# A change to a kernel

A Trainium2 kernel in Tile for eight cores. Each change is traced through the code before it is run; then its result is given, and at the end why.

## The inputs

From the reference program:

~~~python
kernel_name = 'mk_recurrent_d2_jaxref_r8_7eacc9'
~~~

The reference program's inputs, by name, type and shape, before any split over the cores:

~~~text
L0_attn_x: bfloat16 [4, 512, 128]
L0_attn_Wq: bfloat16 [128, 128]
L0_attn_Wk: bfloat16 [128, 128]
L0_attn_Wv: bfloat16 [128, 128]
L0_attn_Wo: bfloat16 [128, 128]
L0_attn_bo: bfloat16 [128]
L0_attn_wk_comp: bfloat16 [16]
L0_attn_wv_comp: bfloat16 [16]
L0_attn_pe: bfloat16 [16, 128]
L0_attn_Wg: bfloat16 [128, 3]
L0_attn_bg: bfloat16 [3]
L0_ffn_W1: bfloat16 [8, 128, 512]
L0_ffn_b1: bfloat16 [8, 512]
L0_ffn_W2: bfloat16 [8, 512, 128]
L0_ffn_b2: bfloat16 [8, 128]
L0_ffn_Wr: bfloat16 [128, 8]
L0_ffn_br: bfloat16 [8]
L1_attn_ln_w: bfloat16 [128]
L1_attn_ln_b: bfloat16 [128]
L1_attn_W_qkv: bfloat16 [128, 384]
L1_attn_b_qkv: bfloat16 [384]
L1_attn_W_proj: bfloat16 [128, 128]
L1_attn_b_proj: bfloat16 [128]
L1_ffn_gate_w: bfloat16 [128, 8]
L1_ffn_gate_b: bfloat16 [8]
L1_ffn_w1: bfloat16 [8, 128, 512]
L1_ffn_b1: bfloat16 [8, 512]
L1_ffn_w2: bfloat16 [8, 512, 128]
L1_ffn_b2: bfloat16 [8, 128]
~~~

## The kernel

This version passes the check below. Parts that the changes do not touch are left out, as marked.

~~~python
import contextlib
import functools
import ml_dtypes
import numpy as np
import concourse.bass as bass
import concourse.tile as tile
from concourse import mybir
from concourse.libnrt import (
    PhysicalAddress,
    get_dma_mask_from_physical,
    logical_to_physical_core_id,
)
F32 = mybir.dt.float32
BF = mybir.dt.bfloat16
U32 = mybir.dt.uint32
AF = mybir.ActivationFunctionType
ALU = mybir.AluOpType
AX = mybir.AxisListType
BIG = 1.0e30
SCALE = float(1.0 / np.sqrt(8.0))
EPS = 1e-5
GROUPS = [list(range(8))]
ACT_SET = 6
def input_shard_spec():
    return {"L0_attn_x": (("core_a", "core_b"), None, None)}
def _bf(a):
    return np.ascontiguousarray(a.astype(ml_dtypes.bfloat16))
@functools.cache
def _tables():
# ... lines 30 to 33 left out
    for half in range(2):
        pos = np.concatenate([(1 - half) * 256 + np.arange(256), half * 256 + np.arange(256)])
        ang = pos[:, None].astype(np.float32) * inv[None, :]
        C, S = np.cos(ang), np.sin(ang)
        cs.append(np.concatenate([C.T[f_of_d], S.T[f_of_d]], axis=1))
        r = np.arange(32)[:, None]
        mk = np.zeros((32, 8, 96), np.float32)
        kk = np.arange(64)[None, :]
        n = np.arange(32)[None, :]
        for j in range(8):
            ok = (kk <= r + 32) & (kk > r)
# ... lines 45 to 49 left out
        mask.append(np.tile(mk.reshape(32, 768), (4, 1)))
        stab.append(half * 256 + 32 * np.arange(8)[None, :] + (d % 32)[:, None])
    ang = np.arange(512)[:, None].astype(np.float32) * inv[None, :]
    trig = np.concatenate([np.cos(ang), np.sin(ang)], axis=1).reshape(4, 128, 8).transpose(1, 0, 2)
    ident = np.eye(128, dtype=np.float32)
    rep = np.zeros((128, 128), np.float32)
    for i in range(4):
        for c in range(4):
            rep[32 * i + np.arange(32), 32 * c + np.arange(32)] = -BIG
    A = np.zeros((128, 4, 112), np.float32)
    for i in range(4):
        for j in range(4):
            A[32 * i + 3 * j + 0, j, 0:64] = 1
            A[32 * i + 3 * j + 1, j, 64:96] = 1
            A[32 * i + 3 * j + 2, j, 96:112] = 1
    c4 = np.arange(4)[None, :]
    hm = (((d % 32) // 8)[:, None] == c4).astype(np.float32)
    em = ((d % 32)[:, None] == (8 * c4 + 8) % 32).astype(np.float32)
    fm = (f_of_d[:, None] == c4).astype(np.float32)
    ind = ((d // 16)[:, None] == np.arange(8)[None, :]).astype(np.float32)
    ind16 = (d[:, None] == (d % 16)[None, :]).astype(np.float32)
    com_a = np.concatenate([ident, ind16, hm, fm, ind, trig.reshape(128, 32)], axis=1)
    com_b = np.concatenate([rep, A.reshape(128, 448)], axis=1)
    cneg = np.tile((-1e-30 * (np.arange(8) + 1))[None, :], (128, 1))
    iota8 = np.tile(np.arange(8)[None, :], (128, 1))
    kk16 = np.tile((np.arange(16) % 8)[None, :], (128, 1))
    com_f32 = np.concatenate([cneg, iota8, kk16, hm, em, ident[:, 0:8]], axis=1)
    half_f32 = np.stack([np.concatenate([com_f32, t], axis=1) for t in stab]).astype(np.float32)
    return _bf(np.stack(cs)), _bf(np.stack(mask)), half_f32, _bf(com_a), _bf(com_b)
def _ranks(arm):
    base = arm.logical - arm.logical % 8
    phys = [logical_to_physical_core_id(base + q, arm.node_id_4, trn_type="TRN2") for q in range(8)]
    return arm.logical % 8, phys
def _target(arm, rank):
    me, phys = _ranks(arm)
    pa = PhysicalAddress.from_phys(phys[rank], node_id=arm.node_id_4)
    return dict(
        pid=pa.pnc,
        routing_id=pa.rid,
        dma_engine_mask=get_dma_mask_from_physical(int(arm) % 128, phys[rank]),
    )
def kernel(tc, ins, outs):
# ... lines 92 to 103 left out
    with sb_cm as sb:
        cnt = [0]
        pools = {}
        def T(shape, dt=BF, name=None):
            cnt[0] += 1
            return sb.tile(list(shape), dt, name=f"{name or 't'}_{cnt[0]}")
        def psum(tag):
            def alloc(shape, dt=F32):
                cnt[0] += 1
                return pools[tag].tile(list(shape), dt, name=f"{tag}_{cnt[0]}", tag=tag)
            return alloc
        PS, PF, ACC = psum("ps"), psum("pf"), psum("acc")
        EP, RP, OX, FB = psum("ep"), psum("rp"), psum("ox"), psum("ff")
        def mm(o, l, r, start, stop, chk=False):
            return te.matmul(o, l, r, start=start, stop=stop, skip_group_check=not chk)
        x_in = ins["L0_attn_x"]
# ... lines 120 to 127 left out
        )
        ident = com[:, 0:128]
        ind16 = com[:, 128:256]
        hm = com[:, 256:260]
# ... lines 132 to 142 left out
        cneg, iota8, kk16 = hf[:, 0:8], hf[:, 8:16], hf[:, 16:32]
        hm32, em32, id8, spos = hf[:, 32:36], hf[:, 36:40], hf[:, 40:48], hf[:, 48:56]
        sc.dma_start(out=W3[:, 256:384], in_=ins["L0_attn_Wv"][:, :])
        W1s, W2s = [], []
# ... lines 147 to 149 left out
        def load_w(L, n1, n2):
            for hh in range(2):
                es = slice(4 * hh, 4 * hh + 4)
                nc.sync.dma_start(out=W1s[L][:, es, :], in_=ins[n1][es, :, :].rearrange("e p h -> p e h"))
            for hh in range(2):
                es = slice(4 * hh, 4 * hh + 4)
                nc.sync.dma_start(
                    out=W2s[L][:, es, :, :], in_=ins[n2][es, :, :].rearrange("e (p c) d -> p e c d", c=4)
                )
# ... lines 159 to 209 left out
        b2o = T([128, 128], BF, "b2o")
        onerow = ident[:, 0:1].to_broadcast([128, 128])
        rwp = T([128, 2, 128], BF, "rwp")
        v.memset(rwp[:], 0.0)
# ... lines 214 to 229 left out
        every = nc.dram_tensor("gathered", [1792, 128], BF)
# ... lines 231 to 236 left out
        def rsqrt(var, rows, scale=1.0, bias=EPS, sgn=-0.5, name="rs"):
            l = T([128, rows], F32, name + "l")
            bt = T([128, 1], F32, name + "b")
            v.memset(bt[:], bias)
            sc.activation(l[:], var, AF.Ln, scale=scale, bias=bt[:])
            r = T([128, rows], F32, name)
            sc.activation(r[:], l[:], AF.Exp, scale=sgn)
            return r, l
# ... lines 245 to 250 left out
        bcol = T([128, 2], F32, "bcol")
        bqm = T([128, 4], F32, "bqm")
        x1 = T([128, 2, 128], F32, "x1")
        xnT = T([128, 512], BF, "xnT")
        def l0():
# ... lines 256 to 261 left out
            rstd, _ = rsqrt(mv[:, :, 1], 4, name="rstd0")
            v.tensor_scalar(w3sp[:, :, 0], w3p[:, :, 1], -1.0, None, ALU.mult)
            v.tensor_copy(w3sp[:, :, 1], w3p[:, :, 0])
            wcx = PS([128, 2])
# ... lines 266 to 277 left out
            RT = T([128, 4, 72], BF, "RT")
# ... lines 279 to 285 left out
            for t in range(4):
                te.transpose(xTp[:, 128 * t : 128 * t + 128], xn[:, t, :], ident)
            v.tensor_copy(RT[:, :, 64:72], wblk[:, 1, :].unsqueeze(1).to_broadcast([128, 4, 8]))
            Gp = PS([128, 4, 80])
# ... lines 290 to 296 left out
            G = T([128, 8, 4, 8], BF, "G")
# ... lines 298 to 309 left out
            Up = ACC([128, 4, 32])
            mm(Up[:], W3[:, 128:256], G[:, 0:4, :, :], True, False)
            mm(Up[:], W3s[:, 128:256], G[:, 4:8, :, :], False, True)
            Uq = ACC([128, 4])
            mm(Uq[:], W3[:, 0:128], Gqs[:, 0:4], True, False)
            mm(Uq[:], W3s[:, 0:128], Gqs[:, 4:8], False, True)
            lgp = PF([128, 2, 11])
            for t in range(2):
                mm(lgp[:, t, :], xnT[:, 256 + 128 * t : 384 + 128 * t], Wgr[:], True, False)
                mm(lgp[:, t, :], onerow, rowb[:, 0:11], False, True)
            kp = PS([128, 512])
            mm(kp[:], W3[:, 128:256], xnT[:], True, True)
# ... lines 322 to 336 left out
            kcs = T([128, 48], BF, "kcs")
            v.tensor_scalar(kcs[:, 0:32], ckf[:], pecs[:], None, ALU.add)
            qsb = T([128, 1], BF, "qsb")
            v.tensor_copy(qsb[:], qsum[:])
# ... lines 341 to 353 left out
            qT = T([128, 256], BF, "qT")
            v.tensor_tensor(qT[:], q12[:, 0, :], q12[:, 1, :], ALU.add)
            qk_s = T([128, 2, 512], BF, "k12")
            pos = T([128, 2, 8], F32, "pos")
            v.scalar_tensor_tensor(
# ... lines 359 to 362 left out
                ALU.mult,
                ALU.add,
            )
            v.tensor_tensor(qk_s[:, 0, :], kps[:, 0, :], Ct, ALU.mult)
            v.tensor_tensor(qk_s[:, 1, :], kps[:, 1, :], St, ALU.mult)
            kT = T([128, 512], BF, "kT")
            v.tensor_tensor(kT[:], qk_s[:, 0, :], qk_s[:, 1, :], ALU.add)
            kall = T([128, 8, 112], BF, "kall")
            hT = T([128, 8, 4, 256], BF, "hT0")
# ... lines 372 to 377 left out
            for i in range(2):
                idx = g.value_load(ix8[0:1, i : i + 1], min_val=0, max_val=31)
                cols.append((idx * 16 + (1 - half) * 256) % 512)
            g.tensor_scalar(qbd[:, :, 3, :], qv, hm32[:, 3:4], None, ALU.mult)
            for i in range(2):
                g.tensor_copy(
# ... lines 384 to 402 left out
            g.memset(wpad[:], 0.0)
            def ups(*chunks, on="A", pool=None):
                for ch in chunks:
                    e, c2 = divmod(ch, 2)
                    hp = (pool or PF)([128, 2, 256])
                    fold = ch < 8
                    for k in range(2):
                        c = 2 * c2 + k
                        if fold:
                            mm(
                                hp[:, k, :], b1v[:, :, c], ident[:, e : e + 1].to_broadcast([128, 256]),
                                True, False,
                            )
                        mm(hp[:, k, :], w1v[:, e, :, c], xnT[:, 256:512], not fold, True)
# ... lines 417 to 420 left out
                    for k in range(2):
                        bias = b1f[:, e, 2 * c2 + k : 2 * c2 + k + 1]
                        if on == "A":
                            sc.activation(ho[:, k, :], hp[:, k, :], AF.Relu, bias=bias)
                        else:
                            v.tensor_scalar(ho[:, k, :], hp[:, k, :], bias, 0.0, ALU.add, ALU.max)
            sc.activation(kall[:, :, 64:96], kcs[:, 0:32].unsqueeze(1).to_broadcast([128, 8, 32]), AF.Copy)
            ups(0, 1)
            for c in range(1, 3):
                sc.activation(qbd[:, :, c, :], qv, AF.Copy, scale=hm32[:, c : c + 1])
            v.tensor_tensor(
                msk2[:, :, 96:112],
# ... lines 433 to 437 left out
            v.tensor_copy(kall[:, :, 32:64], kT[:, 256:512].rearrange("p (j k) -> p j k", j=8))
            v.tensor_scalar(qbd[:, :, 0, :], qv, hm32[:, 0:1], None, ALU.mult)
            def down(t, eh, pool):
                yp = pool([128, 4, 128])
# ... lines 442 to 458 left out
            def vproj0(hh):
                vp = ACC([64, 4, 128])
                for k in range(4):
                    j = 4 * hh + k
                    mm(vp[:, k, :], xnT[:, 224 + 32 * j : 288 + 32 * j], W3[:, 256:384], True, True)
                sc.activation(
                    Vw[:, 4 * hh : 4 * hh + 4, :, 0:8],
                    vp[:].rearrange("p j (h d) -> p j h d", h=16),
                    AF.Copy,
                )
# ... lines 469 to 471 left out
            def rows(t):
                rps[t] = [PS([128, 4, 112]) for _ in range(4)]
                for i, P in enumerate(G4):
                    mm(rps[t][i][:], rep[P, :], msk2[P, 4 * t : 4 * t + 4, :], True, False)
                for k in range(4):
                    j = 4 * t + k
                    for i, P in enumerate(G4):
                        mm(
                            rps[t][i][:, k, :],
                            qbd[P, j].rearrange("p c q -> p (c q)"),
                            kall[P, j, :],
                            False,
                            k == 3,
                        )
            def rmax(t, i):
                v.tensor_reduce(
                    R4[t][:, i, :, :],
                    rps[t][i][:].rearrange("p j (s k) -> p j s k", k=16),
                    AX.X,
                    ALU.max,
                )
            def mneg(t):
                R = R4[t]
# ... lines 495 to 506 left out
            def ntr(t):
                nTp = ACC([128, 128], BF)
                te.transpose(nTp[:], negm0[t][:].rearrange("p i r -> p (i r)"), ident)
                return nTp
            def ncopy(nTp):
                nT = T([128, 128], BF, "nT")
                v.tensor_copy(nT[:], nTp[:])
                return nT
            def l0_sc(t, nT):
                tps = [PS([112, 4, 128]) for _ in range(4)]
                for k in range(4):
                    j = 4 * t + k
                    for i, P in enumerate(G4):
                        mm(tps[i][:, k, :], Aseg[P, k, :], nT[P, :], k == 0, False)
                    for i, P in enumerate(G4):
                        mm(tps[i][:, k, :], msk2[P, j, :], rep[P, :], False, False)
                    for i, P in enumerate(G4):
                        mm(
                            tps[i][:, k, :],
                            kall[P, j, :],
                            qbd[P, j].rearrange("p c q -> p (c q)"),
                            False,
                            k == 3,
                        )
                return tps
            def l0_exp(t, tps):
                PT = T([112, 4, 4, 4, 32], BF, "PT")
                for i in range(4):
                    sc.activation(
                        PT[:, i, :, :, :].rearrange("p c j q -> p j c q"),
                        tps[i][:].rearrange("p j (c q) -> p j c q", c=4),
                        AF.Exp,
                        scale=SCALE,
                    )
                return PT
# ... lines 542 to 571 left out
            def l0_norm(t, ow, ocs):
                den = T([128, 3, 16], F32, "den")
                ocv = ocs[:].rearrange("p h (s k) -> p s h k", s=2)
                v.tensor_scalar(den[:, 0:2, :], ocv[:, :, :, 8], 1e-30, None, ALU.max)
                v.tensor_scalar(den[:, 2, :], ow[:, :, 8], 1e-30, None, ALU.max)
                v.reciprocal(den[:], den[:])
                v.tensor_tensor(
# ... lines 579 to 591 left out
            def l0_add(o3):
                o01 = T([128, 128], BF, "o01")
                fl = o3[:].rearrange("p s h d -> p s (h d)")
                v.tensor_tensor(o01[:], fl[:, 0], fl[:, 1], ALU.add)
                v.tensor_tensor(o01[:], o01[:], fl[:, 2], ALU.add)
                return o01
            def l0_proj(t, o01):
                oTp = PS([128, 128], BF)
                te.transpose(oTp[:], o01[:], ident)
                v.tensor_copy(oT[:, 128 * t : 128 * t + 128], oTp[:])
                s0 = PS([128, 128])
                mm(s0[:], onerow, rowb[:, 16:144], True, False)
                mm(s0[:], oT[:, 128 * t : 128 * t + 128], Wo[:], False, True)
                return s0
            ups(2, pool=ACC)
            sr = T([128, 2, 8], F32, "sr")
            v.tensor_tensor(sr[:], lgs[:, :, 3:11], cneg.unsqueeze(1).to_broadcast([128, 2, 8]), ALU.max)
# ... lines 609 to 619 left out
            v.tensor_tensor(rmask[:], sr[:], m8[:, :, 1:2].to_broadcast([128, 2, 8]), ALU.is_ge)
            rows(0)
            for i in range(4):
                rmax(0, i)
            rex = T([128, 2, 8], F32, "rex")
            sc.activation(rex[:], rd[:], AF.Exp)
            gex = T([128, 2, 3], F32, "gex")
            sc.activation(gex[:], glg[:], AF.Exp)
            vcp = ACC([128, 128])
            mm(vcp[:], xcs[:], W3[:, 256:384], True, False)
            mm(vcp[:], wvp[:], pe[:], False, True)
            sc.activation(Vcs[64:96, :, 0:8], vcp[64:96, :].rearrange("p (h d) -> p h d", h=16), AF.Copy)
            sc.activation(Vcs[96:112, :, 9:17], vcp[96:112, :].rearrange("p (h d) -> p h d", h=16), AF.Copy)
            vproj0(0)
            vproj0(1)
            ups(3, 4, 5)
            mneg(0)
            v.tensor_tensor(rex[:], rex[:], rmask[:], ALU.mult)
            gsm = T([128, 2], F32, "gsm")
            v.reduce_sum(gsm[:], gex[:], axis=AX.X)
            rows(1)
            nTp0 = ntr(0)
            rmax(1, 0)
            nT0 = ncopy(nTp0)
            for i in range(1, 4):
                rmax(1, i)
            ups(6, 7, 8, 9, 10)
            mneg(1)
            rsum = T([128, 2], F32, "rsum")
            v.reduce_sum(rsum[:], rex[:], axis=AX.X)
            v.reciprocal(gsm[:], gsm[:])
            v.reciprocal(rsum[:], rsum[:])
            gat = T([128, 2, 3], F32, "gat")
            v.tensor_tensor(gat[:], gex[:], gsm[:].unsqueeze(2).to_broadcast([128, 2, 3]), ALU.mult)
            v.tensor_tensor(
                rwp[:, :, 0:8], rex[:], rsum[:].unsqueeze(2).to_broadcast([128, 2, 8]), ALU.mult
            )
            down(0, 0, ACC)
            ups(11)
            tps0 = l0_sc(0, nT0)
            nTp1 = ntr(1)
            PT0 = l0_exp(0, tps0)
            rwTp = ACC([128, 256], BF)
            for t in range(2):
                te.transpose(rwTp[:, 128 * t : 128 * t + 128], rwp[:, t, :], ident)
            nT1 = ncopy(nTp1)
            rwT = T([128, 256], BF, "rwT")
            v.tensor_copy(rwT[:], rwTp[:])
            ups(14, 15, on="D")
            ups(12, 13)
            tps1 = l0_sc(1, nT1)
            PT1 = l0_exp(1, tps1)
            oo0 = l0_pv(0, PT0)
            o3_0 = l0_norm(0, *oo0)
            down(1, 0, PF)
            o01_0 = l0_add(o3_0)
            down(0, 1, PF)
            oo1 = l0_pv(1, PT1)
            o3_1 = l0_norm(1, *oo1)
            down(1, 1, PF)
            s0_0 = l0_proj(0, o01_0)
            o01_1 = l0_add(o3_1)
            lnw32 = T([128, 1], F32, "lnw32")
            g.tensor_copy(lnw32[:], lnwb[:, 0:1])
            g.tensor_scalar(Wl[:], Wqkv[:], lnw32[:], None, ALU.mult)
            y0 = ACC([128, 2, 128])
            for t in range(2):
                mm(y0[:, t, :], rwT[:, 128 * t : 128 * t + 128], b2pad[:], t == 0, False)
            for e4 in range(2):
                for t in range(2):
                    for e in range(4 * e4, 4 * e4 + 4):
                        mm(y0[:, t, :], ident, ys0[:, t, e, :], False, e == 7)
            e1 = T([128, 2, 128], F32, "g0e")
            yc = T([128, 2, 128], F32, "g0y")
            v.tensor_scalar(yc[:], y0[:], -40.0, None, ALU.max)
            sc.activation(e1[:], yc[:], AF.Exp, scale=-1.0)
            sc.activation(e1[:], e1[:], AF.Ln, bias=1.0)
            sc.activation(e1[:], e1[:], AF.Exp, scale=-1.0)
            s0_1 = l0_proj(1, o01_1)
            bcp = PF([128, 2])
            for k in range(2):
                mm(bcp[:, k : k + 1], Wqkv[:, 128 * k : 128 * k + 128], lnwb[:, 1:2], True, True)
            bvp = PF([1, 128])
            mm(bvp[:], lnwb[:, 1:2], Wqkv[:, 256:384], True, True)
            v.tensor_tensor(bcol[:], bcp[:], bqk[:], ALU.add)
            v.tensor_scalar(bqm[:], hm32, bcol[:, 0:1], None, ALU.mult)
            v.tensor_tensor(rowb[0:1, 272:400], bvp[:], bv[:], ALU.add)
            g0 = T([128, 2, 128], F32, "g0g")
            v.tensor_tensor(g0[:], e1[:], y0[:], ALU.mult)
            for t, s0 in ((0, s0_0), (1, s0_1)):
                tmp = T([128, 128], F32, "tmp")
                v.tensor_tensor(tmp[:], g0[:, t, :], s0[:], ALU.mult)
                v.tensor_tensor(x1[:, t, :], tmp[:], xo[:, t, :], ALU.add)
        def l1():
            mv1 = T([128, 2, 2], F32, "mv1")
            for t in range(2):
                st6 = T([128, 6], F32, "st6b")
                v.bn_stats(st6[:], x1[:, t, :])
                v.bn_aggr(mv1[:, t, :], st6[:])
            rs, lrs = rsqrt(mv1[:, :, 1], 2, scale=1.0 + EPS, bias=EPS * EPS, name="rs1")
            rstd1, _ = rsqrt(mv1[:, :, 1], 2, name="rstd1")
            irs = T([128, 2], F32, "irs")
            sc.activation(irs[:], lrs[:], AF.Exp, scale=0.5)
            ir2 = T([128, 2], F32, "ir2")
            v.tensor_tensor(ir2[:], irs[:], rstd1[:], ALU.mult)
            zn = T([128, 2, 128], BF, "zn")
            z = T([128, 2, 128], F32, "z")
            for t in range(2):
                v.tensor_scalar(zn[:, t, :], x1[:, t, :], mv1[:, t, 0:1], rs[:, t : t + 1], ALU.subtract, ALU.mult)
            zTp = RP([128, 256], BF)
            for t in range(2):
                te.transpose(zTp[:, 128 * t : 128 * t + 128], zn[:, t, :], ident)
            zT = T([128, 256], BF, "zT")
            v.tensor_copy(zT[:], zTp[:])
            for t in range(2):
                g.tensor_scalar(z[:, t, :], x1[:, t, :], mv1[:, t, 0:1], rstd1[:, t : t + 1], ALU.subtract, ALU.mult)
            for arm in tc.SwitchCoreId([mybir.EngineType.Pool], n=256):
                me, _ = _ranks(arm)
                cc.remote_dma(zoth[:], zT[:], remote_sem=cc.sems[0], **_target(arm, me ^ 1))
                cc.wait_inc(cc.sems[0], 16, acquire=[zoth[:]])
            lp = RP([128, 2, 8])
            for t in range(2):
                mm(lp[:, t, :], zT[:, 128 * t : 128 * t + 128], gw[:], True, True)
            qp1 = FB([128, 256])
            mm(qp1[:], Wl[:, 0:128], zT[:], True, True)
            qb1 = T([128, 4, 256], BF, "qb1")
            def qmask(c):
                sc.activation(
                    qb1[:, c, :], qp1[:], AF.Identity, bias=bqm[:, c : c + 1], scale=hm32[:, c : c + 1]
                )
            k1 = T([128, 512], BF, "k1")
            k1x = T([128, 4, 512], BF, "k1x")
            def kproj(src, o):
                kp_ = (RP if o else EP)([128, 256])
                mm(kp_[:], Wl[:, 128:256], src, True, True)
                sc.activation(k1[:, 256 * o : 256 * o + 256], kp_[:], AF.Identity, bias=bcol[:, 1:2])
                ks = slice(256 * o, 256 * o + 256)
                for c in range(4):
                    g.tensor_scalar(
                        k1x[:, c, ks], k1[:, ks], hm32[:, c : c + 1], em32[:, c : c + 1], ALU.mult, ALU.add
                    )
            def vproj(src, o):
                vp_ = EP([128, 2, 128])
                for t in range(2):
                    mm(vp_[:, t, :], src[:, 128 * t : 128 * t + 128], Wl[:, 256:384], True, False)
                    mm(vp_[:, t, :], onerow, rowb[:, 272:400], False, True)
                return vp_
            def vproj_ev(vp_, o):
                sc.activation(
                    V1[:, 2 * o : 2 * o + 2, :, 0:8], vp_[:].rearrange("p t (h d) -> p t h d", h=16), AF.Copy
                )
            lg = T([128, 2, 8], F32, "lg")
            for t in range(2):
                v.scalar_tensor_tensor(lg[:, t, :], lp[:, t, :], ir2[:, t : t + 1], gb[:], ALU.mult, ALU.add)
            n8 = T([128, 2, 8], F32, "n8")
            i8 = T([128, 2, 8], U32, "i8")
            for t in range(2):
                v.max(n8[:, t, :], lg[:, t, :])
                v.max_index(i8[:, t, :], n8[:, t, :], lg[:, t, :])
            ld = T([128, 2, 8], F32, "ld")
            v.tensor_tensor(ld[:], lg[:], n8[:, :, 0:1].to_broadcast([128, 2, 8]), ALU.subtract)
            qmask(0)
            kproj(zT[:], 0)
            lex = T([128, 2, 8], F32, "lex")
            sc.activation(lex[:], ld[:], AF.Exp)
            d2 = T([128, 2], F32, "d2")
            v.tensor_tensor(d2[:], n8[:, :, 1], n8[:, :, 0], ALU.subtract)
            p2 = T([128, 2], F32, "p2")
            sc.activation(p2[:], d2[:], AF.Exp)
            lsum = T([128, 2], F32, "lsum")
            v.reduce_sum(lsum[:], lex[:], axis=AX.X)
            v.reciprocal(lsum[:], lsum[:])
            i2f = T([128, 2, 2], F32, "i2f")
            v.tensor_copy(i2f[:], i8[:, :, 0:2])
            dif = T([128, 2], F32, "dif")
            v.scalar_tensor_tensor(dif[:], p2[:], 0.0, i2f[:, :, 1], ALU.is_gt, ALU.mult)
            v.tensor_tensor(dif[:], dif[:], i2f[:, :, 0], ALU.max)
            v.tensor_tensor(lsum[:], lsum[:], ir2[:], ALU.mult)
            oh = wpad[:, :, 32:40]
            v.tensor_tensor(
                oh,
                iota8.unsqueeze(1).to_broadcast([128, 2, 8]),
                dif[:].unsqueeze(2).to_broadcast([128, 2, 8]),
                ALU.is_equal,
            )
            v.tensor_tensor(lex[:], lex[:], lsum[:].unsqueeze(2).to_broadcast([128, 2, 8]), ALU.mult)
            v.tensor_tensor(wpad[:, :, 0:8], lex[:], oh, ALU.mult)
            vproj_ev(vproj(zT[:], 0), 0)
            ox = OX([128, 512])
            for _ in range(4):
                mm(ox[:], ident, xnT[:], True, True)
            qmask(1)
            qmask(2)
            kproj(zoth[:], 1)
            vp1 = vproj(zoth[:], 1)
            wTp = RP([128, 256], BF)
            for t in range(2):
                te.transpose(wTp[:, 128 * t : 128 * t + 128], wpad[:, t, :], ident)
            wT = T([128, 256], BF, "wT")
            sc.activation(wT[:], wTp[:], AF.Copy)
            vproj_ev(vp1, 1)
            qmask(3)
            trq = ox[:, 288:416]
            os_ = [ox[:, 144 * t : 144 * t + 144].rearrange("p (h k) -> p h k", h=16) for t in range(2)]
            res = T([128, 2, 128], BF, "res")
            w1, w2 = W1s[1], W2s[1]
            w1v1 = w1[:].rearrange("p e (q c) -> p e q c", c=4)
            b1ov = b1o[:].rearrange("p (q c) -> p q c", c=4)
            hT1 = T([128, 4, 256], BF, "hT1")
            ys = T([128, 2, 8, 128], BF, "ys")
            us = [(t, c) for t in range(2) for c in range(4)]
            rps, qxs, PTs1, hps, ysr = {}, {}, {}, {}, {}
            def R(u, i):
                t, c = us[u]
                P = slice(32 * i, 32 * i + 32)
                rps[u, i] = RP([128, 512])[:]
                mm(rps[u, i], qb1[P, c, 128 * t : 128 * t + 128], k1[P, :], True, True)
            def r(u, i):
                t, c = us[u]
                row = (8 * c + 8) % 32
                with nc.allow_low_precision(reason="softmax shift"):
                    v.tensor_reduce(negm1[:, t, c, i, row : row + 1], rps[u, i], AX.X, ALU.max, negate=True)
            def TR(u):
                t, c = us[u]
                mm(trq, negm1[:, t, c].rearrange("p i r -> p (i r)"), ident, True, True)
            def QX(u):
                t, c = us[u]
                qx = T([128, 128], BF, "qx")
                v.tensor_tensor(qx[:], trq, qb1[:, c, 128 * t : 128 * t + 128], ALU.add)
                qxs[u] = qx
            def E(u, k):
                t, c = us[u]
                if k == 0:
                    PTs1[u] = T([128, 4, 4, 128], BF, "PT1")
                PT, qx = PTs1[u], qxs[u]
                for i in (2 * k, 2 * k + 1):
                    tp = EP([128, 512])
                    P = slice(32 * i, 32 * i + 32)
                    for kt in range(4):
                        ks = slice(128 * kt, 128 * kt + 128)
                        mm(tp[:, ks], k1x[P, c, ks], qx[P, :], kt == 0, kt == 3)
                    sc.activation(
                        PT[:, i, :, :], tp[:].rearrange("p (a q) -> p a q", a=4), AF.Exp, scale=SCALE
                    )
            def V(u, i0=0, i1=4):
                t, c = us[u]
                for i in range(i0, i1):
                    h = 4 * i + c
                    for kt in range(4):
                        mm(os_[t][:, h, :], PTs1[u][:, i, kt, :], V1[:, kt, h, :], kt == 0, kt == 3)
            def up(n):
                c2, k, part = n // 4, (n // 2) % 2, n % 2
                c = 2 * c2 + k
                if n % 4 == 0:
                    hps[0] = FB([128, 2, 256])
                hp = hps[0]
                for e in range(4 * part, 4 * part + 4):
                    mm(hp[:, k, :], w1v1[:, e, :, c], xe1[:, e, :], e == 0 and k == 0, False)
                if part:
                    mm(hp[:, k, :], b1ov[:, :, c], wT[:], False, True)
                if n % 4 == 3:
                    sc.activation(hT1[:, 2 * c2 : 2 * c2 + 2, :], hp[:], AF.Relu)
            def down(n):
                t, e, part = (n // 2) % 2, 4 * (n // 4), n % 2
                if part == 0:
                    ysr[0] = FB([128, 4, 128])
                yp = ysr[0]
                for c in range(2 * part, 2 * part + 2):
                    mm(yp[:], hT1[:, c, 128 * t : 128 * t + 128], w2[:, e : e + 4, c, :], c == 0, c == 3)
                if part:
                    yr = T([128, 4, 128], BF, "ysr")
                    sc.activation(yr[:], yp[:], AF.Copy)
                    g.tensor_tensor(
                        ys[:, t, e : e + 4, :],
                        yr[:],
                        oh[:, t, e : e + 4].unsqueeze(2).to_broadcast([128, 4, 128]),
                        ALU.mult,
                    )
            def ysum(y1, part):
                if part == 0:
                    for t in range(2):
                        mm(y1[:, t, :], wT[:, 128 * t : 128 * t + 128], b2o[:], t == 0, False)
                for t in range(2):
                    for e in range(4 * part, 4 * part + 4):
                        mm(y1[:, t, :], ident, ys[:, t, e, :], False, e == 7)
            def out_norm(t):
                o = os_[t]
                rc = T([128, 16], F32, "rc")
                v.reciprocal(rc[:], o[:, :, 8])
                on = T([128, 128], BF, "on")
                v.tensor_tensor(
                    on[:].rearrange("p (h d) -> p h d", h=16),
                    o[:, :, 0:8],
                    rc[:].unsqueeze(2).to_broadcast([128, 16, 8]),
                    ALU.mult,
                )
                return on
            def out_proj(t, on):
                sp = RP([128, 128])
                mm(sp[:], onerow, rowb[:, 144:272], True, False)
                oTp = RP([128, 128], BF)
                te.transpose(oTp[:], on[:], ident)
                oT1 = T([128, 128], BF, "oT1")
                v.tensor_copy(oT1[:], oTp[:])
                mm(sp[:], oT1[:], Wp[:], False, True)
                return sp
            def send():
                for arm in tc.SwitchCoreId([mybir.EngineType.Pool], n=256):
                    me, phys = _ranks(arm)
                    if me != 0:
                        dst = every[256 * (me - 1) : 256 * me, :].rearrange("(t p) d -> p t d", p=128)
                        cc.remote_dma(dst, res[:], remote_sem=cc.sems[1], **_target(arm, 0))
                    else:
                        n_in = sum(
                            get_dma_mask_from_physical(phys[q], phys[0]).bit_count() for q in range(1, 8)
                        )
                        cc.wait_inc(cc.sems[1], n_in, acquire=[every[:, :]])
            xe1 = T([128, 8, 256], BF, "xe1")
            wb = T([128, 8, 256], BF, "wb")
            def bcast(e0, n, bp_):
                for k in range(n):
                    e = e0 + k
                    mm(bp_[:, k, :], ident[:, e : e + 1].to_broadcast([128, 128]), wT[:], True, True)
                sc.activation(wb[:, e0 : e0 + n, :], bp_, AF.Copy)
            def xmul(e, n, eng):
                eng.tensor_tensor(
                    xe1[:, e : e + n, :],
                    wb[:, e : e + n, :],
                    zT[:].unsqueeze(1).to_broadcast([128, n, 256]),
                    ALU.mult,
                )
            R(0, 0)
            R(0, 1)
            R(0, 2)
            r(0, 0)
            r(0, 1)
            bcast(0, 2, EP([128, 2, 256])[:])
            bcast(2, 2, EP([128, 2, 256])[:])
            R(0, 3)
            r(0, 2)
            r(0, 3)
            bcast(4, 2, EP([128, 2, 256])[:])
            bcast(6, 2, FB([128, 2, 256])[:])
            R(1, 0)
            mm(ox[:], ident, xnT[:], True, True)
            xmul(0, 2, v)
            xmul(2, 2, g)
            e1 = T([128, 2, 128], F32, "g1e")
            yc = T([128, 2, 128], F32, "g1y")
            g1 = T([128, 2, 128], F32, "g1g")
            ups = [functools.partial(up, n) for n in range(8)]
            dns = [functools.partial(down, n) for n in range(8)]
            F = {2: ups[3:6], 3: ups[6:8], 4: dns[0:2], 5: dns[2:4], 6: dns[4:6], 7: dns[6:8]}
            TR(0)
            R(1, 1)
            QX(0)
            xmul(4, 2, v)
            xmul(6, 2, g)
            R(1, 2)
            E(0, 0)
            ups[0]()
            r(1, 0)
            r(1, 1)
            R(1, 3)
            E(0, 1)
            R(2, 0)
            ups[1]()
            r(1, 2)
            R(2, 1)
            r(1, 3)
            ups[2]()
            for u in range(2, 8):
                fs = list(F.get(u, ()))
                TR(u - 1)
                r(u, 0)
                QX(u - 1)
                fs[0]()
                R(u, 2)
                R(u, 3)
                E(u - 1, 0)
                r(u, 1)
                r(u, 2)
                V(u - 2)
                fs[1]()
                if u < 7:
                    R(u + 1, 0)
                    R(u + 1, 1)
                r(u, 3)
                E(u - 1, 1)
                if len(fs) > 2:
                    fs[2]()
            TR(7)
            QX(7)
            on0 = out_norm(0)
            y1 = FB([128, 2, 128])
            ysum(y1, 0)
            E(7, 0)
            V(6)
            E(7, 1)
            sp0 = out_proj(0, on0)
            w0 = T([128, 128], F32, "w0")
            v.tensor_tensor(w0[:], z[:, 0, :], sp0[:], ALU.add)
            ysum(y1, 1)
            v.tensor_scalar(yc[:], y1[:], -40.0, None, ALU.max)
            sc.activation(e1[:], yc[:], AF.Exp, scale=-1.0)
            sc.activation(e1[:], e1[:], AF.Ln, bias=1.0)
            sc.activation(e1[:], e1[:], AF.Exp, scale=-1.0)
            V(7)
            on1 = out_norm(1)
            sp1 = out_proj(1, on1)
            v.tensor_tensor(g1[:], e1[:], y1[:], ALU.mult)
            g.tensor_tensor(w0[:], w0[:], g1[:, 0, :], ALU.mult)
            g.tensor_tensor(res[:, 0, :], w0[:], x1[:, 0, :], ALU.add)
            s1 = T([128, 128], F32, "s1")
            v.tensor_tensor(s1[:], z[:, 1, :], sp1[:], ALU.add)
            v.tensor_tensor(s1[:], s1[:], g1[:, 1, :], ALU.mult)
            v.tensor_tensor(res[:, 1, :], s1[:], x1[:, 1, :], ALU.add)
            send()
            return res
        E3 = {mybir.EngineType.PE, mybir.EngineType.Activation, mybir.EngineType.DVE}
        def scoped(spec, body, engines):
            with contextlib.ExitStack() as st:
                for tag, bufs in spec:
                    pools[tag] = st.enter_context(tc.psum_pool(name=tag, bufs=bufs))
                with tc.manual_schedule(engines=engines):
                    return body()
        scoped((("ps", 4), ("pf", 2), ("acc", 2)), l0, E3 | {mybir.EngineType.Pool})
        res = scoped((("ep", 3), ("rp", 3), ("ox", 1), ("ff", 1)), l1, E3)
        cc_cm.__exit__(None, None, None)
        of = out[:, :, :].rearrange("b s d -> (b s) d")
        with tc.If(pid == 0):
            nc.sync.dma_start(out=of[256:2048, :], in_=every[:, :])
        sc.dma_start(out=of[0:256, :].rearrange("(t p) d -> p t d", p=128), in_=res[:])
~~~

## The check

Each version is built for the chip and then run in the instruction-level simulator with its race detector on. The run must end, and the outputs must be finite and agree with the reference within bounds. A version can fail by a data race, a semaphore race, a deadlock, NaN or inf, wrong values, a read of memory that it has not written, or a refusal by the build. The simulator fills memory that was never written with NaN and refuses most reads of bytes that still belong to an earlier tile. Tile gives a tile its slot at its first write; tiles of one tag take their slots in the order in which the code first writes them, while other ready work may be reordered; a deadlock over slots is found when the kernel is built.

## Change 1, to the kernel above

~~~diff
--- before.py
+++ after.py
@@ -817,8 +817,6 @@
                 te.transpose(wTp[:, 128 * t : 128 * t + 128], wpad[:, t, :], ident)
             wT = T([128, 256], BF, "wT")
             sc.activation(wT[:], wTp[:], AF.Copy)
-            vproj_ev(vp1, 1)
-            qmask(3)
             trq = ox[:, 288:416]
             os_ = [ox[:, 144 * t : 144 * t + 144].rearrange("p (h k) -> p h k", h=16) for t in range(2)]
             res = T([128, 2, 128], BF, "res")
@@ -895,13 +893,20 @@
                         oh[:, t, e : e + 4].unsqueeze(2).to_broadcast([128, 4, 128]),
                         ALU.mult,
                     )
+                    if n < 6:
+                        g.tensor_tensor(
+                            ys[:, t, e : e + 2, :], ys[:, t, e : e + 2, :], ys[:, t, e + 2 : e + 4, :], ALU.add
+                        )
+                        g.tensor_tensor(ys[:, t, e, :], ys[:, t, e, :], ys[:, t, e + 1, :], ALU.add)
             def ysum(y1, part):
                 if part == 0:
                     for t in range(2):
                         mm(y1[:, t, :], wT[:, 128 * t : 128 * t + 128], b2o[:], t == 0, False)
-                for t in range(2):
-                    for e in range(4 * part, 4 * part + 4):
-                        mm(y1[:, t, :], ident, ys[:, t, e, :], False, e == 7)
+                    terms = [(0, 0), (1, 0), (0, 4)]
+                else:
+                    terms = [(1, e) for e in range(4, 8)]
+                for t, e in terms:
+                    mm(y1[:, t, :], ident, ys[:, t, e, :], False, e == (4, 7)[t])
             def out_norm(t):
                 o = os_[t]
                 rc = T([128, 16], F32, "rc")
@@ -950,10 +955,11 @@
                 )
             R(0, 0)
             R(0, 1)
-            R(0, 2)
             r(0, 0)
             r(0, 1)
             bcast(0, 2, EP([128, 2, 256])[:])
+            vproj_ev(vp1, 1)
+            R(0, 2)
             bcast(2, 2, EP([128, 2, 256])[:])
             R(0, 3)
             r(0, 2)
@@ -969,7 +975,15 @@
             g1 = T([128, 2, 128], F32, "g1g")
             ups = [functools.partial(up, n) for n in range(8)]
             dns = [functools.partial(down, n) for n in range(8)]
-            F = {2: ups[3:6], 3: ups[6:8], 4: dns[0:2], 5: dns[2:4], 6: dns[4:6], 7: dns[6:8]}
+            none = lambda: None
+            F = {
+                2: (ups[2], ups[3], none),
+                3: (ups[4], ups[5], ups[6]),
+                4: (ups[7], dns[0], dns[1]),
+                5: (none, dns[2], dns[3]),
+                6: (none, dns[4], dns[5]),
+                7: (none, dns[6], none),
+            }
             TR(0)
             R(1, 1)
             QX(0)
@@ -982,17 +996,21 @@
             r(1, 1)
             R(1, 3)
             E(0, 1)
-            R(2, 0)
+            qmask(3)
             ups[1]()
             r(1, 2)
+            R(2, 0)
             R(2, 1)
             r(1, 3)
-            ups[2]()
             for u in range(2, 8):
-                fs = list(F.get(u, ()))
+                fs = F[u]
                 TR(u - 1)
-                r(u, 0)
-                QX(u - 1)
+                if u == 2:
+                    QX(u - 1)
+                    r(u, 0)
+                else:
+                    r(u, 0)
+                    QX(u - 1)
                 fs[0]()
                 R(u, 2)
                 R(u, 3)
@@ -1004,22 +1022,23 @@
                 if u < 7:
                     R(u + 1, 0)
                     R(u + 1, 1)
+                else:
+                    dns[7]()
                 r(u, 3)
                 E(u - 1, 1)
-                if len(fs) > 2:
-                    fs[2]()
+                fs[2]()
             TR(7)
             QX(7)
             on0 = out_norm(0)
+            E(7, 0)
             y1 = FB([128, 2, 128])
             ysum(y1, 0)
-            E(7, 0)
+            E(7, 1)
             V(6)
-            E(7, 1)
+            ysum(y1, 1)
             sp0 = out_proj(0, on0)
             w0 = T([128, 128], F32, "w0")
             v.tensor_tensor(w0[:], z[:, 0, :], sp0[:], ALU.add)
-            ysum(y1, 1)
             v.tensor_scalar(yc[:], y1[:], -40.0, None, ALU.max)
             sc.activation(e1[:], yc[:], AF.Exp, scale=-1.0)
             sc.activation(e1[:], e1[:], AF.Ln, bias=1.0)
@@ -1027,7 +1046,8 @@
             V(7)
             on1 = out_norm(1)
             sp1 = out_proj(1, on1)
-            v.tensor_tensor(g1[:], e1[:], y1[:], ALU.mult)
+            for t in range(2):
+                v.tensor_tensor(g1[:, t, :], e1[:, t, :], y1[:, t, :], ALU.mult)
             g.tensor_tensor(w0[:], w0[:], g1[:, 0, :], ALU.mult)
             g.tensor_tensor(res[:, 0, :], w0[:], x1[:, 0, :], ALU.add)
             s1 = T([128, 128], F32, "s1")
~~~

### Trace

1. The hunks in order.
 - Hunk 1 removes `vproj_ev(vp1, 1)` and `qmask(3)` after the `wT` copy. It touches the `vp1` tile (tag `ep`), `qp1` (tag `ff`), `V1` and `qb1[:, 3]`.
 - Hunk 2 adds Pool pre-sums into `ys` for `n < 6`, and gives `ysum` a new term list.
 - Hunk 3 puts `R(0, 2)` after `bcast(0, 2, ...)` and reinserts `vproj_ev(vp1, 1)` before it.
 - Hunk 4 rewrites the filler table `F`.
 - Hunk 5 reinserts `qmask(3)` after `E(0, 1)`, shifts `R(2, 0)`, drops the separate `ups[2]()`, and puts `QX` before `r` at u = 2.
 - Hunk 6 calls `dns[7]()` inside u = 7, moves `E(7, 0)`, `E(7, 1)` and `ysum(y1, 1)`.
 - Hunk 7 splits the `g1` product by `t`.

2. The schedule around l1. `scoped((("ep", 3), ("rp", 3), ("ox", 1), ("ff", 1)), l1, E3)` gives 3 + 3 + 1 + 1 = 8 PSUM banks, which is all eight 2 KiB banks that the Trainium skill counts per partition. `tc.manual_schedule(engines=engines)` with PE, Activation and DVE is read as keeping these three queues in written order; Pool is left outside. The Trainium skill describes the ScalarE queue as strict FIFO, so an ACT instruction at the head that waits blocks everything behind it.

3. Does the later `vproj_ev(vp1, 1)` starve tag `ep`? The tiles are `kproj(zT)` as 1, `vproj(zT)` as 2, `vp1` as 3. `bcast(0, 2)` is tile 4 and takes the slot of tile 1, evacuated by the earlier `sc.activation(k1...)`. `bcast(2, 2)` is tile 5 and takes tile 2's, evacuated by the first `vproj_ev`. `bcast(4, 2)` is tile 6 and takes tile 3's, whose reader `vproj_ev(vp1, 1)` now stands on ACT after the copy of tile 4 and before the copy of tile 5. That reader waits only for the `vp1` matmuls, long issued. `V1` blocks 2 and 3 are first needed in `V(0)` at u = 2. This one closes.

4. Tag `rp`. `zTp`, `lp`, `kp_`, `wTp` are 1 to 4; `R(0,0)` and `R(0,1)` are 5 and 6, on the slots of `lp` and `kp_`. `R(0,2)` is 7, on the slot of `wTp`, read by `sc.activation(wT[:], wTp[:], AF.Copy)`, written earlier. `R(0,3)` is 8, on the slot of `R(0,0)`, freed by `r(0, 0)`. Later `R(2,0)` takes the slot of `R(1,1)`, whose `r(1, 1)` is before it on DVE, and `R(2,1)` that of `R(1,2)`, read by `r(1, 2)`. At u = 2, `QX(1)` before `r(2, 0)` waits only for `TR(1)`, which needs `r(1, 0..3)`, all earlier. No cycle here.

5. Does the later `qmask(3)` hold tag `ff`? `qp1 = FB([128, 256])` is the first `ff` tile, and `ff` has one slot. Its readers are the four calls of `sc.activation(qb1[:, c, :], qp1[:], AF.Identity, ...)`. Previously all four were written before any further `FB` tile. The next `FB` tile is in the unchanged line `bcast(6, 2, FB([128, 2, 256])[:])`, between hunks 3 and 5. The one after that is `hps[0] = FB([128, 2, 256])` in `up(0)`, called through `ups[0]()`, also before `E(0, 1)`.

6. Running it by hand. PE reaches the first matmul of `bcast(6, 2)`. Its tile needs the single `ff` slot, so it must wait for the release of `qp1`, which depends on all accessors of `qp1`, `qmask(3)` included. ACT order is now: `qmask(0)`, ..., `qmask(1)`, `qmask(2)`, the zoth `k1` copy, the `wT` copy, the copy of `bcast(0)`, `vproj_ev(vp1)`, the copies of `bcast(2)` and `bcast(4)`, then `sc.activation(wb[:, 6:8, :], bp_, AF.Copy)`, the four ACT exponentials of `E(0, 0)` and `E(0, 1)`, and only then `qmask(3)`. The copy into `wb[:, 6:8, :]` needs the matmuls of `bcast(6, 2)`. Those matmuls need `qmask(3)`, which stands behind the copy on the same queue.

7. A correction of the count in step 6: each `E(u, k)` has two exponentials, so there are four over both halves, as stated; the extra obstacle is that `E(0, 0)` is on PE after `bcast(6, 2)`, so it cannot run either. Could another slot break the loop? No: `("ff", 1)` has one, and no hunk moves `qp1` or that `bcast` to another tag. Could `qmask(3)` be drawn forward? Its inputs `qp1`, `bqm` and `hm32` are ready early, so a free scheduler could place it first; but Activation is in `E3`, the set handed to manual scheduling. The internals of that call are not printed, and this is the remaining doubt.

8. The Pool sums. In `down`, n = 1, 3, 5 give (t, e) = (0,0), (1,0), (0,4); n = 7 gives (1,4) and is not folded. For n = 1 the adds are `ys[:, 0, 0:2] += ys[:, 0, 2:4]`, then block 0 += block 1, leaving the sum of four in block 0. `ysum` uses (0,0), (1,0), (0,4) and then (1,4) to (1,7): every group counted once, with `stop` at (0,4) and (1,7). Operands are bf16 in SBUF, legal for GpSimd, and outputs exactly overlay the first input. Tile orders the dependent adds. The values agree apart from bf16 rounding.

9. Fillers. The calls run `ups` 2 to 7 over u = 2 to 4, `dns` 0 to 7 over u = 4 to 7, in order. Each `ff` pair is finished before the next opens: `ups[7]` evacuates before `dns[0]`, and `dns[7]` before `y1`. `ysum(y1, 1)` waits for the Pool product of n = 7, whose ACT source was written before it. The split `g1` writes the same bytes as before.

10. Weighing. The sums, fillers and moved `vproj_ev` hold. The moved `qmask(3)` closes a ring: PE `bcast(6, 2)` waits for the `ff` slot, the slot for `qmask(3)`, `qmask(3)` for its place behind the ACT copy, and the copy for PE. It depends on no timing under the written order, so the build is expected to find a slot deadlock.

Verdict before the run: it deadlocks (chance of passing: 8 in 100).

### Result

The version deadlocked.

~~~text
concourse.bass_interp.DeadlockException: Deadlock detected!
Tile ff_230_1692 (needed by I-1693, InstMatmult from kernel.py::118) is waiting for a slot of tag 'ff' of pool 'ff' (bufs=1); all of that tag's slots are held by ff_197_1590.
If the tiles on a line above must be live at the same time, raise bufs= for their tag or give some of them another tag.
Core 0, ins I-1694, InstMatmult from kernel.py::118 deadlocked waiting for instruction I-1693, InstMatmult from kernel.py::118 to start in instruction I-1694
Core 0, ins I-1695, InstActivation from kernel.py::948 deadlocked waiting for instruction I-1693, InstMatmult from kernel.py::118 to complete in instruction I-1695
Core 0, ins I-1695, InstActivation from kernel.py::948 deadlocked waiting for instruction I-1694, InstMatmult from kernel.py::118 to complete in instruction I-1695
Core 0, ins I-1697, InstMatmult from kernel.py::118 deadlocked waiting for instruction I-1694, InstMatmult from kernel.py::118 to start in instruction I-1697
Core 0, ins I-1708, InstTensorTensor from kernel.py::846 deadlocked waiting for instruction I-1704, InstMatmult from kernel.py::118 to complete in instruction I-1708
Core 0, ins I-1708, InstTensorTensor from kernel.py::846 deadlocked waiting for instruction I-1698, InstMatm
~~~

## Trying a fix

Step 6 found this ring: `ff_230_1692` is the tile of `bcast(6, 2)`, `ff_197_1590` is `qp1`, and I-1695 is the ACT copy. `qmask(3)` must precede that allocation; moving only the broadcast to another tag would leave `ups[0]()` blocked likewise.

~~~diff
--- before.py
+++ after.py
@@ -966,4 +966,5 @@
             r(0, 3)
             bcast(4, 2, EP([128, 2, 256])[:])
+            qmask(3)
             bcast(6, 2, FB([128, 2, 256])[:])
             R(1, 0)
@@ -997,5 +998,4 @@
             R(1, 3)
             E(0, 1)
-            qmask(3)
             ups[1]()
             r(1, 2)
~~~

With all four readers of `qp1` ahead of the next `ff` tile, the slot is released without needing any later PE work. `qmask(3)` is still deferred past three broadcasts and precedes `R(3, 0)`, its first consumer. No tile is added. A second fault could hide in the filler order or the Pool sums, but recounting finds each `ff` tile evacuated first, and the one-hot `oh` leaves one nonzero term per token. Chance of passing: 91 in 100.

The patched version passed the check.

The run confirms that the earlier `qmask(3)` ends the deadlock; the patched version was not run on a chip. "`qmask(3)` must precede that allocation" holds of the slot, which is given at the first write; in the written order it asks only that `qmask(3)` stand on ACT ahead of the `wb` copy that waits for the tile. The patch cures the fault and gives up deferring `qmask(3)` past `E(0, 1)`. Its old place after the `wT` copy would serve too.

## Why change 1 failed

The deciding rule comes from the code and the message: with bufs=1, no reader of the old tile may stand on a hand-ordered queue behind work that waits for the next tile's first write. In the starting kernel `qmask(3)` stood before every `bcast`, so all four readers of `qp1` came ahead of the next `ff` tile on ACT.

On a chip. The build stops while the instructions are being ordered, so no program exists and nothing reaches a chip.

The trace in hindsight. The forecast of a deadlock was right, and by the real cause. Steps 5 and 6 decided it.

Step 3's count, "`kproj(zT)` as 1, `vproj(zT)` as 2, `vp1` as 3", stands: `(RP if o else EP)` puts the tile of `kproj(zoth[:], 1)` in tag `rp`. Step 7 calls itself a correction but only confirms the count of step 6. Step 9's "Each `ff` pair" is loose, since one `ff` tile serves four `up` calls and two `down` calls, but the order that it claims holds.

The reading of `manual_schedule` in step 2, kept as a doubt in step 7, was a guess about unprinted internals; both results are consistent with ACT keeping written order. The Pool sums of step 8, the fillers of step 9 and the moved `vproj_ev` of step 3 stand unchanged in the patched version, which passed with them together; no run tested them alone.

To carry over. When a reader of a tile is moved later on a hand-ordered queue, find the tile that takes its slot next, which in a one-slot tag is the next tile of the tag. Check that nothing ahead of the moved reader on its queue is that tile's first write or waits for it, directly or through other queues.
